# A change to a kernel

A Trainium2 kernel in raw Bass. Each change is traced through the code before it is run; then its result is given, and at the end why.

## The inputs

From the reference program:

~~~python
kernel_name = 'mk_hybrid_d2_jaxref_r8_ca6d5e'
~~~

The reference program's inputs, by name, type and shape:

~~~text
L0_attn_a_X: float32 [16, 256, 128]
L0_attn_a_W_q: float32 [128, 256]
L0_attn_a_W_k: float32 [128, 256]
L0_attn_a_W_v: float32 [128, 256]
L0_attn_a_W_o: float32 [256, 128]
L0_attn_a_lambda_q1: float32 [8, 16]
L0_attn_a_lambda_k1: float32 [8, 16]
L0_attn_a_lambda_q2: float32 [8, 16]
L0_attn_a_lambda_k2: float32 [8, 16]
L0_attn_a_rms_scale: float32 [32]
L0_attn_b_Wq: float32 [128, 128]
L0_attn_b_Wk: float32 [128, 128]
L0_attn_b_Wv: float32 [128, 128]
L0_attn_b_Wo: float32 [128, 128]
L0_ffn_gate_w: float32 [128, 8]
L0_ffn_gate_b: float32 [8]
L0_ffn_sh_w1: float32 [128, 512]
L0_ffn_sh_b1: float32 [512]
L0_ffn_sh_w2: float32 [512, 128]
L0_ffn_sh_b2: float32 [128]
L0_ffn_ew1: float32 [8, 128, 512]
L0_ffn_eb1: float32 [8, 512]
L0_ffn_ew2: float32 [8, 512, 128]
L0_ffn_eb2: float32 [8, 128]
L1_attn_a_Wq: float32 [128, 128]
L1_attn_a_bq: float32 [128]
L1_attn_a_Wk: float32 [128, 128]
L1_attn_a_bk: float32 [128]
L1_attn_a_Wv: float32 [128, 128]
L1_attn_a_bv: float32 [128]
L1_attn_b_gamma1: float32 [128]
L1_attn_b_W_in: float32 [384, 128]
L1_attn_b_conv_w: float32 [192, 1, 4]
L1_attn_b_conv_b: float32 [192]
L1_attn_b_W_gates: float32 [384, 192]
L1_attn_b_b_gates: float32 [384]
L1_attn_b_forget_base: float32 [192]
L1_attn_b_W_out: float32 [128, 192]
L1_attn_b_gamma2: float32 [128]
L1_attn_b_W_grow: float32 [512, 128]
L1_attn_b_W_shrink: float32 [128, 256]
L1_ffn_norm1_w: float32 [128]
L1_ffn_norm2_w: float32 [128]
L1_ffn_wq: float32 [128, 128]
L1_ffn_wk: float32 [128, 128]
L1_ffn_wv: float32 [128, 128]
L1_ffn_wo: float32 [128, 128]
L1_ffn_router_w: float32 [128, 8]
L1_ffn_sh_gate: float32 [128, 256]
L1_ffn_sh_up: float32 [128, 256]
L1_ffn_sh_down: float32 [256, 128]
L1_ffn_e_gate: float32 [8, 128, 256]
L1_ffn_e_up: float32 [8, 128, 256]
L1_ffn_e_down: float32 [8, 256, 128]
~~~

## The kernel

This version passes the check below. Parts that the changes do not touch are left out, as marked.

~~~python
from contextlib import ExitStack
import concourse.bass as bass
from concourse import mybir
F32 = mybir.dt.float32
F32R = mybir.dt.float32r
BF16 = mybir.dt.bfloat16
ALU = mybir.AluOpType
ACT = mybir.ActivationFunctionType
AX = mybir.AxisListType.X
P = 128
D = 128
SEQ = 256
NSEQ = 16
TPS = SEQ // P
BLK = 512
TPB = BLK // P
NBLK = NSEQ * SEQ // BLK
PAD = TPB
NT = NSEQ * TPS + 2 * PAD
E = 8
E_CONST = 2.718281828459045
BIG = 1e30
class Chain:
    def __init__(self, eng, sem, base):
        self.eng, self.sem, self.base, self.n = eng, sem, base, 0
    def __call__(self, ins):
        self.n += 1
        ins.then_inc(self.sem, 1)
        self.eng.wait_ge(self.sem, self.base + self.n)
# ... lines 30 to 32 left out
    def sb(self, name, shape, dt=F32):
        return self.ctx.enter_context(self.nc.sbuf_tensor(name, shape, dt))
    def bank(self, name, banks=1):
        return self.ctx.enter_context(self.nc.psum_tensor(name, [P, 512 * banks], F32))
    def sem(self, name):
        s = self.nc.alloc_semaphore(name)
        self.sems.append(s)
        return s
# ... lines 41 to 44 left out
def split_weights(nc, tag, parts, width):
# ... lines 46 to 51 left out
    with nc.Block() as block:
        @block.sync
        def _(sp):
            for n, (loads, _, _) in enumerate(parts):
# ... lines 56 to 62 left out
        def _(act):
            for n, (loads, high, _) in enumerate(parts):
# ... lines 65 to 67 left out
        def _(dve):
            for n, (loads, high, low) in enumerate(parts):
                dve.wait_ge(high_done, n + 1)
                dve.tensor_tensor(low, raw[:, n % RING, :], high.bitcast(F32), ALU.subtract).then_inc(low_done, 1)
    st.close()
def expert_stage(nc, tag, kind, G, w):
    X, ident, WH, WL = G["X"], G["ident"], G["WH"], G["WL"]
    gelu = kind == "gelu"
    SRC = X if gelu else G["Y"]
    EW = 1024 if gelu else 768
    CH = 4 if gelu else 2
    U = (E + 1) * CH
    R = 4 if gelu else 3
    HB = 4 if gelu else 2
# ... lines 82 to 85 left out
    sb, sem = (lambda n, s, d=F32: st.sb(f"{tag}_{n}", s, d)), (lambda n: st.sem(f"{tag}_{n}"))
# ... lines 87 to 93 left out
    xT = sb("xT", [P, BLK])
    xh = [sb(f"xh{k}", [P, BLK], F32R) for k in range(2)]
    xl = [sb(f"xl{k}", [P, BLK], F32R) for k in range(2)]
    lg, l2, o1, o2, cc, ex, sel, comb = [sb(n, [P, TPB, E]) for n in ("lg", "l2", "o1", "o2", "cc", "ex", "sel", "comb")]
    r1, r2, r3 = [sb(n, [P, TPB]) for n in ("r1", "r2", "r3")]
    rank = sb("rank", [P, TPB, E])
# ... lines 100 to 102 left out
    gwh = sb("gwh", [P, E], F32R)
    gwl = sb("gwl", [P, E], F32R)
    cTh = [sb(f"cTh{k}", [E, BLK], F32R) for k in range(2)]
    cTl = [sb(f"cTl{k}", [E, BLK], F32R) for k in range(2)]
    selr = sb("selr", [E, E, D])
# ... lines 108 to 114 stand in the diff
    gl = [sb(f"gl{k}", [P, BLK], F32R) for k in range(R)]
    if gelu:
        b1 = sb("b1", [P, (E + 1) * CH])
        b2 = sb("b2", [P, 1])
        gb = sb("gb", [P, E])
# ... lines 120 to 122 left out
    else:
        s32 = sb("s32", [P, 2, BLK])
        nw = sb("nw", [P, 1])
    hb = [st.bank(f"{tag}_hb{k}", 1 if gelu else 2) for k in range(HB)]
    outb = [st.bank(f"{tag}_out{k}") for k in range(2)]
    misc = st.bank(f"{tag}_misc")
    wbb = st.bank(f"{tag}_wbb")
    started = sem("started")
    consts_in, const_ready, split_ready = sem("consts_in"), sem("const_ready"), sem("split_ready")
    mv_ready, rstd_ready, xn_ready, xadd_done = sem("mv_ready"), sem("rstd_ready"), sem("xn_ready"), sem("xadd_done")
    xT_psum, xT32_ready, xhigh_ready, xT_ready = sem("xT_psum"), sem("xT32_ready"), sem("xhigh_ready"), sem("xT_ready")
    logits_psum, lx_ready, ex_ready, comb_ready = sem("logits_psum"), sem("lx_ready"), sem("ex_ready"), sem("comb_ready")
    combT_psum, chigh_ready, combT_ready = sem("combT_psum"), sem("chigh_ready"), sem("combT_ready")
# ... lines 136 to 141 stand in the diff
    NCONST = 4 if gelu else 2
    with nc.Block() as block:
        @block.sync
        def _(sp):
            sp.dma_start(gwr[:, :], w["gate_w"]).then_inc(consts_in, 16)
            if gelu:
# ... lines 148 to 150 left out
                sp.dma_start(gb[:, :], w["gate_b"].rearrange("(a e) -> a e", a=1).to_broadcast([P, E])).then_inc(consts_in, 16)
# ... lines 152 to 154 left out
        NCIN = 16 * (6 if gelu else 2)
        @block.gpsimd
        def _(pool):
            pool.memset(econst[:, :, :], E_CONST)
            pool.memset(epst[:, :], w["eps"])
            pool.memset(half[:, :], -0.5)
            for e in range(E):
                pool.memset(rank[:, :, e:e + 1], float(E - e))
            pool.memset(selr[:, :, :], 0.0).then_inc(const_ready, 1)
# ... lines 164 to 170 stand in the diff
                    ch(pool.tensor_tensor(rs2[:, :], mv[:, :, 1], epst[:, 0:mv.shape[1]], ALU.add))
                else:
                    ch(pool.tensor_tensor(rs[:, :], mv[:, :, 0], mv[:, :, 0], ALU.mult))
                    ch(pool.tensor_tensor(rs2[:, :], rs[:, :], mv[:, :, 1], ALU.add))
                    ch(pool.tensor_tensor(rs[:, :], rs2[:, :], epst[:, :], ALU.add))
                pool.tensor_tensor(rs[:, :], (rs2 if gelu else rs)[:, :], half[:, :], ALU.pow).then_inc(rstd_ready, 1)
                assert ch.n == NPOOL
# ... lines 178 to 191 stand in the diff
            act.wait_ge(started, 1)
            def turn(b):
                act.wait_ge(xT_psum, b + 1)
                if gelu:
                    act.activation(xT[:, :], misc[:, :], ACT.Identity).then_inc(xT32_ready, 1)
                else:
                    act.activation(xT[:, :], misc[:, :], ACT.Identity, scale=nw[:, :]).then_inc(xT32_ready, 1)
            def high(b, n):
                act.wait_ge(hid_done, b * U + n + 1 + HB)
                act.wait_ge(g_free, b * U + n + 1)
                act.activation(gh[n % R][:, :], g32[:, n % R, :], ACT.Identity).then_inc(hi_done, 1)
            def spread(b, e):
                act.wait_ge(wb_psum, b * E + e)
                act.wait_ge(out_free, b * (E + 1) + e - 1 + 2)
                act.activation(wbc[:, e % 2, :], wbb[:, :], ACT.Identity).then_inc(wb_copied, 1)
            turn(0)
            with act.Fori(0, NBLK // 2) as i:
                for p in range(2):
                    b = i * 2 + p
                    for n in range(U):
                        e, c = divmod(n, CH)
                        act.wait_ge(h_psum, b * U + n + 1)
                        if gelu:
                            act.wait_ge(g_free, b * U + n + 1)
                            act.activation(g32[:, n % R, :], hb[n % HB][:, :], ACT.Gelu_apprx_tanh, bias=b1[:, n:n + 1])
                            act.activation(gh[n % R][:, :], hb[n % HB][:, :], ACT.Gelu_apprx_tanh,
                                           bias=b1[:, n:n + 1]).then_inc(hid_done, 1)
                        else:
# ... lines 220 to 235 stand in the diff
            dve.tensor_copy(gwh[:, :], gwr[:, :])
            dve.tensor_copy(selE[:, :, :], selr[:, :, :]).then_inc(split_ready, 1)
            if gelu:
                dve.tensor_copy(eb2h[:, :], eb2r[:, :]).then_inc(split_ready, 1)
            dve.wait_ge(split_ready, 2 if gelu else 1)
            dve.tensor_tensor(gwl[:, :], gwr[:, :], gwh[:, :].bitcast(F32), ALU.subtract).then_inc(split_ready, 1)
            if gelu:
                dve.tensor_tensor(eb2l[:, :], eb2r[:, :], eb2h[:, :].bitcast(F32), ALU.subtract).then_inc(split_ready, 1)
            def stat(b):
                ch = Chain(dve, prep_chain, b * NPREP)
# ... lines 246 to 252 left out
            def norm(b):
                dve.wait_ge(rstd_ready, b + 1)
                for t in range(TPB):
                    if gelu:
                        last = dve.tensor_scalar(xn[:, t, :], SB_[:, b + 1, t, :], mv[:, t, 0:1], rs[:, t:t + 1], ALU.subtract, ALU.mult)
# ... lines 258 to 260 left out
            def split_x(b, q):
                dve.wait_ge(xT32_ready, b + 1)
                dve.tensor_copy(xh[q][:, :], xT[:, :]).then_inc(xhigh_ready, 1)
                dve.wait_ge(xhigh_ready, b + 1)
# ... lines 265 to 292 stand in the diff
                dve.wait_ge(ex_ready, b * k + 1)
                ch(dve.reduce_sum(r1[:, :], ex[:, :, :], AX))
                if gelu:
                    ch(dve.tensor_tensor(cc[:, :, :], ex[:, :, :], sel[:, :, :], ALU.mult))
                    ch(dve.reduce_sum(r2[:, :], cc[:, :, :], AX))
                    ch(dve.scalar_tensor_tensor(r3[:, :], r1[:, :], 1e-9, r2[:, :], ALU.mult, ALU.add))
                    ch(dve.reciprocal(r1[:, :], r3[:, :]))
                else:
# ... lines 301 to 312 stand in the diff
                dve.wait_ge(chigh_ready, b + 1)
                dve.tensor_tensor(cTl[q][:, :], misc[0:E, :], cTh[q][:, :].bitcast(F32), ALU.subtract).then_inc(combT_ready, 1)
            def spread(b, e):
                dve.wait_ge(wb_psum, b * E + e)
                dve.wait_ge(out_free, b * (E + 1) + e - 1 + 2)
                dve.tensor_copy(wbc[:, e % 2, :], wbb[:, :]).then_inc(wb_copied, 1)
            def combine(b, e, q):
                ob = b * (E + 1) + e
                dve.wait_ge(g_free, b * U + (e + 1) * CH + R)
                if e == 0:
                    if gelu:
                        ins = dve.tensor_scalar(acc[:, q, :], outb[(q + e) % 2][:, :], b2[:, :], None, ALU.add)
                    else:
# ... lines 326 to 336 stand in the diff
            def finish(k):
                dve.wait_ge(fin_psum, k + 1)
                if gelu:
                    dve.wait_ge(xadd_done, k + 1)
                dve.tensor_tensor(XB[:, k, :, :], XB[:, k, :, :], misc[:, :].rearrange("p (t d) -> p t d", d=D), ALU.add).then_inc(fin_done, 1)
            stat(0)
            norm(0)
# ... lines 344 to 349 stand in the diff
                    b = i * 2 + p
                    for n in range(U):
                        e, c = divmod(n, CH)
                        if gelu:
                            dve.wait_ge(hid_done, b * U + n + 1 + HB)
                            dve.tensor_tensor(gl[n % R][:, :], g32[:, n % R, :], gh[n % R][:, :].bitcast(F32), ALU.subtract).then_inc(lo_done, 1)
                            if c == 2 and e + 1 <= E:
                                spread(b, e + 1)
                            if c == 1 and e >= 1:
                                combine(b, e - 1, p)
                            at = {5: 0, 8: 1, 11: 2, 15: 3, 19: 4, 23: 5, 27: 6}.get(n)
                        else:
                            dve.wait_ge(silu_done, b * U + n + 1)
# ... lines 363 to 371 stand in the diff
                            stat(b + 1)
                        elif at == 2:
                            norm(b + 1)
                        elif at == 3:
                            split_x(b + 1, 1 - p)
                        elif at == 4:
                            route1(b + 1)
                        elif at == 5:
# ... lines 380 to 388 stand in the diff
            pe.wait_ge(split_ready, 4 if gelu else 2)
            pe.wait_ge(started, 1)
            def product(out, pairs, first=True, last=True):
                for k, (sh, sl, mh, ml) in enumerate(pairs):
                    pe.matmul(out, sh, mh, start=first and k == 0, stop=False)
# ... lines 394 to 396 left out
            def turn(b):
                pe.wait_ge(xn_ready, b + 1)
                for t in range(TPB):
                    last = pe.transpose(misc[:, t * P:(t + 1) * P], xn[:, t, :], ident[:, :])
                last.then_inc(xT_psum, 1)
            def route(b, q):
                pe.wait_ge(xT_ready, b + 1)
                for t in range(TPB):
                    c = slice(t * P, (t + 1) * P)
                    last = product(misc[:, t * E:(t + 1) * E], [(xh[q][:, c], xl[q][:, c], gwh[:, :], gwl[:, :])])
                last.then_inc(logits_psum, 1)
            def turn_comb(b):
                pe.wait_ge(comb_ready, b + 1)
                for t in range(TPB):
                    last = pe.transpose(misc[0:E, t * P:(t + 1) * P], comb[:, t, :], ident[:, :])
                last.then_inc(combT_psum, 1)
            def first(b, n, q):
                pe.wait_ge(hid_done, b * U + n + 1)
                e, c = divmod(n, CH)
                o = e * EW + c * P
                last = product(hb[n % HB][:, 0:512], [(WH[:, o:o + P], WL[:, o:o + P], xh[q][:, :], xl[q][:, :])])
                if not gelu:
                    o += CH * P
                    last = product(hb[n % HB][:, 512:1024], [(WH[:, o:o + P], WL[:, o:o + P], xh[q][:, :], xl[q][:, :])])
                last.then_inc(h_psum, 1)
            def second(b, n, q):
                e, c = divmod(n, CH)
                ob = b * (E + 1) + e
                o = outb[(q + e) % 2][:, :]
                if c == 0:
                    pe.wait_ge(out_free, ob + 1)
                pe.wait_ge(lo_done, b * U + n + 1)
                k = e * EW + (EW - CH * P) + c * P
                bias = gelu and e == 0 and c == 0
                if bias:
                    product(o, [(eb2h[:, :], eb2l[:, :], cTh[q][:, :], cTl[q][:, :])], True, False)
                last = product(o, [(WH[:, k:k + P], WL[:, k:k + P], gh[n % R][:, :], gl[n % R][:, :])],
                               c == 0 and not bias, c == CH - 1)
# ... lines 435 to 444 stand in the diff
            turn(0)
            route(0, 0)
            turn_comb(0)
            pe.wait_ge(combT_ready, 1)
            for n in range(LAG):
                first(0, n, 0)
            with pe.Fori(0, NBLK // 2) as i:
                for p in range(2):
                    b = i * 2 + p
                    for n in range(U):
                        e, c = divmod(n, CH)
                        if n + LAG < U:
                            first(b, n + LAG, p)
                        else:
                            first(b + 1, n + LAG - U, 1 - p)
# ... lines 460 to 466 stand in the diff
                            pe.wait_ge(fin_done, b + 1)
                            turn(b + 1)
                        elif at == 2:
# ... lines 470 to 476 stand in the diff
    G = {}
    G["X"] = ctx.enter_context(nc.sbuf_tensor("X", [P, NT, D], F32))
    G["Y"] = ctx.enter_context(nc.sbuf_tensor("Y", [P, NT, D], F32))
    G["ident"] = ctx.enter_context(nc.sbuf_tensor("ident", [P, P], F32))
# ... lines 481 to 537 left out
def attention_stage(nc, tag, kind, G, w):
# ... lines 539 to 557 left out
    sb, sem = (lambda n, s, d=F32: st.sb(f"{tag}_{n}", s, d)), (lambda n: st.sem(f"{tag}_{n}"))
# ... lines 559 to 571 left out
    V = [sb(f"V_{k}", [P, TPS, NV, OV]) for k in range(2)]
# ... lines 573 to 581 left out
    credit = sb("credit", [P, 16])
# ... lines 583 to 604 left out
    misc = st.bank(f"{tag}_misc")
# ... lines 606 to 615 left out
    QK = [f"QK{k}" for k in range(NTL)]
    free = [(1, 2), (1, 3)] + [(g, j) for g in (2, 3) for j in range(4)]
    at = {(0, 2): "ctxT", (0, 3): "y", (1, 0): "T"} | dict(zip(free, QK + ["V"]))
    before = ["T"] + QK + ["V", "mT"]
    order = []
    for g in range(NQ):
        order += [at[g, j] for j in range(QUAD) if (g, j) in at] + [f"mT{g}"]
    NM, N0 = len(order), len(before)
    lead = {n: k for k, n in enumerate(before)}
# ... lines 625 to 628 left out
    with nc.Block() as block:
        @block.sync
        def _(sp):
# ... lines 632 to 636 left out
            if diff:
                for k, name in enumerate(("lambda_q1", "lambda_q2", "lambda_k1", "lambda_k2")):
                    sp.dma_start(lamr[:, k, :], w[name].rearrange("h d -> (h d)").unsqueeze(0).to_broadcast([P, NV * DH])).then_inc(w_in, 16)
# ... lines 640 to 645 left out
        def _(pool):
# ... lines 647 to 658 left out
            pool.memset(credit[:, 15:16], 0.0).then_inc(c_pool, 1)
# ... lines 660 to 672 left out
            pool.memset(credit[:, 14:15], 0.0).then_inc(c_pool, 1)
# ... lines 674 to 677 left out
            def root(b):
                pool.wait_ge(mv_ready, b + 1)
                ch = Chain(pool, pool_chain, b * NROOT)
                ch(pool.tensor_tensor(rs2[:, :], mv[:, :, 1], epst[:, 0:mv.shape[1]], ALU.add))
                last = pool.tensor_tensor(rs[:, :], rs2[:, :], half[:, 0:TPS], ALU.pow)
                if full:
                    ch(last)
                    ch(pool.tensor_tensor(rs2[:, :], rs[:, :], rs[:, :], ALU.mult))
                    ch(pool.tensor_tensor(rs3[:, :], rs2[:, :], mv[:, :, 1], ALU.mult))
                    ch(pool.tensor_tensor(rs2[:, :], rs3[:, :], epsr[:, :], ALU.add))
                    last = pool.tensor_tensor(rs3[:, :], rs2[:, :], half[:, 0:TPS], ALU.pow)
                last.then_inc(rstd_ready, 1)
            def maxima(q):
                pool.wait_ge(s_free, 2 + (q + 1) * QUAD)
                pool.tensor_tensor(mh[:, :, :], mx[:, :, :], nil[:, :].rearrange("p (t j) -> p t j", t=TPS), ALU.add).then_inc(m_high, 1)
# ... lines 693 to 696 left out
                pool.tensor_tensor(padm[:, :, :, :, 3 * DH + 1], raw_m, src, ALU.subtract).then_inc(m_ready, 1)
            def head_root(k):
# ... lines 699 to 701 left out
                pool.tensor_tensor(sm2[:, :], sm[:, :], eps_dv[:, :], ALU.add).then_inc(ss_mean, 1)
# ... lines 703 to 722 left out
        def _(act):
            act.wait_ge(started, 1)
            def turned(m):
                act.wait_ge(misc_full, m + 1)
                act.activation(xT[:, :], misc[:, 0:SEQ], ACT.Identity, scale=insc[:, :] if full else 1.0).then_inc(misc_read, 1)
            def high(m, k, nqk):
                act.wait_ge(misc_full, m + 1)
                if k % 2:
                    act.activation(hi2[:, :], misc[:, :], ACT.Identity, bias=colc[:, 2:3]).then_inc(qk_high, 1)
                else:
                    act.activation(hi2[:, :], misc[:, :], ACT.Identity).then_inc(qk_high, 1)
# ... lines 734 to 748 left out
            def ctx_turned(m):
                act.wait_ge(misc_full, m + 1)
                act.activation(cT[:, :], misc[:, 0:NC * SEQ], ACT.Identity, scale=outsc[:, :] if diff else 1.0).then_inc(misc_read, 1)
# ... lines 752 to 774 left out
        def _(dve):
            for j, s in enumerate([s_free] * 2 + [t_free] * 4 + [p_free] * 4 + [o_free] * RO):
                dve.memset(credit[:, j:j + 1], 0.0).then_inc(s, 1)
# ... lines 778 to 793 left out
            dve.reduce_sum(rvec[:, :], rows[:, :, :], AX).then_inc(w_step, 1)
# ... lines 795 to 812 left out
            if diff:
                dve.tensor_tensor(lamp[:, :, :], lamr[:, 0:2, :], lamr[:, 2:4, :], ALU.mult).then_inc(w_step, 1)
                dve.wait_ge(w_step, 3)
                dve.reduce_sum(lams[:, :], lamp[:, :, :].rearrange("p a (h d) -> p (a h) d", d=DH), AX).then_inc(w_step, 1)
                dve.memset(wmap[:, :, 0:1], 1.0)
                dve.wait_ge(c_pool, 6)
                dve.tensor_tensor(lamp[:, 0, 0:NV], lame[:, NV:2 * NV], lame[:, 0:NV], ALU.subtract).then_inc(w_step, 1)
# ... lines 820 to 822 left out
            dve.memset(credit[:, 13:14], 0.0).then_inc(started, 1)
# ... lines 824 to 843 left out
            def split_x(b, m):
# ... lines 845 to 847 left out
                dve.tensor_tensor(xl[:, :], xT[:, :], xh[:, :].bitcast(F32), ALU.subtract).then_inc(xT_ready, 1)
            def stack(b, m, k, q):
                dve.wait_ge(qk_high, b * NTL + k + 1)
                n, c = k % 2, slice((k // 2) * 512, (k // 2 + 1) * 512)
                dve.scalar_tensor_tensor((KS if n else Q1)[q][:, c], hi2[:, :].bitcast(F32), colc[:, n:n + 1], misc[:, :], ALU.mult, ALU.add).then_inc(misc_read, 1)
            def top(hg, j):
                dve.wait_ge(s_psum, hg + 1)
                dve.reduce_max(mx[:, :, j], sbank[j % 2][:, :].rearrange("p (t k) -> p t k", t=TPS), AX).then_inc(s_free, 1)
            def with_max(m, g, q):
                dve.wait_ge(misc_full, m + 1)
                c = slice(g * QT * SEQ, (g + 1) * QT * SEQ)
                dve.tensor_tensor(Q2[g % 2][:, :], Q1[q][:, c].bitcast(F32), misc[:, 0:QT * SEQ], ALU.add).then_inc(misc_read, 1)
            def normalise(k):
# ... lines 861 to 863 left out
                if not diff:
                    dve.tensor_tensor(ctx[:, :, :].rearrange("p t (h d) -> p t h d", d=DV), O[:, :, :, 0:DV],
                                      rec[:, :, :].unsqueeze(3).to_broadcast([P, TPS, NMAP, DV]), ALU.mult).then_inc(ctx_ready, 1)
# ... lines 867 to 873 left out
                dve.reduce_sum(ss[:, :], T2[:, 0, :, :], AX).then_inc(ss_ready, 1)
            def normalise2(k):
                if diff:
                    dve.wait_ge(rr_ready, k + 1)
                    dve.tensor_tensor(ctx[:, :, :].rearrange("p t (h d) -> p (t h) d", d=DV), Dd[:, :, :, :].rearrange("p t h d -> p (t h) d"),
                                      rr[:, :].unsqueeze(2).to_broadcast([P, TPS * NV, DV]), ALU.mult).then_inc(ctx_ready, 1)
            def split_ctx(k, m):
# ... lines 881 to 883 left out
                dve.tensor_tensor(cTl[:, :], cT[:, :], cTh[:, :].bitcast(F32), ALU.subtract).then_inc(cT_ready, 1)
            def add_y(k, m, q):
                dve.wait_ge(misc_full, m + 1)
                y = misc[:, 0:SEQ].rearrange("p (t d) -> p t d", d=D)
                if full:
                    dve.tensor_tensor(YS[:, k + S0 - 1, :, :], y, xhat[:, q, :, :], ALU.add).then_inc(misc_read, 1)
                    dve.wait_ge(misc_read, m + 1)
                    dve.memset(credit[:, 12:13], 0.0).then_inc(y_done, 1)
                else:
                    dve.tensor_tensor(XS[:, k + S0 - 1, :, :], XS[:, k + S0 - 1, :, :], y, ALU.add).then_inc(misc_read, 1)
# ... lines 894 to 1062 left out
def single_head_stage(nc, tag, G, w):
# ... lines 1064 to 1068 left out
    sb, sem = (lambda n, s, d=F32: st.sb(f"{tag}_{n}", s, d)), (lambda n: st.sem(f"{tag}_{n}"))
# ... lines 1070 to 1076 left out
    QT, KT, V = [sb(f"QT{k}", [P, SEQ]) for k in range(2)], [sb(f"KT{k}", [P, SEQ]) for k in range(2)], [sb(f"V{k}", [P, TPS, D]) for k in range(2)]
    m, nm, rsum, rinv = sb("m", [P, TPS]), sb("nm", [P, TPS]), sb("rsum", [P, TPS]), sb("rinv", [P, TPS])
    Pm, PT = sb("Pm", [P, TPS, SEQ]), sb("PT", [P, TPS, SEQ])
    xb, qkb, vb, scb, ptb, ob = [st.bank(f"{tag}_{n}") for n in ("xb", "qkb", "vb", "scb", "ptb", "ob")]
# ... lines 1081 to 1083 left out
    with nc.Block() as block:
        @block.sync
        def _(sp):
# ... lines 1087 to 1090 left out
            sp.dma_start(bv[:, :], w["bv"].unsqueeze(0).to_broadcast([P, D])).then_inc(w_in, 16)
        @block.gpsimd
        def _(pool):
# ... lines 1094 to 1096 left out
            def root(b):
                pool.wait_ge(mv_ready, b + 1)
                pool.tensor_tensor(rs2[:, :], mv[:, :, 1], epst[:, 0:mv.shape[1]], ALU.add).then_inc(var_ready, 1)
                pool.wait_ge(var_ready, b + 1)
                pool.tensor_tensor(rs[:, :], rs2[:, :], half[:, :], ALU.pow).then_inc(rstd_ready, 1)
# ... lines 1102 to 1130 left out
        def _(dve):
# ... lines 1132 to 1147 left out
            def values(b, q):
                dve.wait_ge(v_psum, b + 1)
                dve.tensor_tensor(V[q][:, :, :], vb[:, 0:SEQ].rearrange("p (t d) -> p t d", d=D),
                                  bv[:, :].unsqueeze(1).to_broadcast([P, TPS, D]), ALU.add).then_inc(v_ready, 1)
# ... lines 1152 to 1156 left out
            with dve.Fori(0, NSEQ // 2) as i:
                for p in range(2):
                    b = i * 2 + p
                    dve.wait_ge(s_psum, b + 1)
                    dve.reduce_max(m[:, :], scb[:, :].rearrange("p (t k) -> p t k", t=TPS), AX).then_inc(m_ready, 1)
# ... lines 1162 to 1213 left out
HC = HID // 2
CONV = 4
def recurrence_in_stage(nc, tag, G, w):
# ... lines 1217 to 1222 left out
    sb, sem = (lambda n, s, d=F32: st.sb(f"{tag}_{n}", s, d)), (lambda n: st.sem(f"{tag}_{n}"))
    spare, credit = sb("spare", [P, 1]), sb("credit", [P, 2])
    epst = sb("epst", [P, 4])
    stats, mv, half = sb("stats", [P, TPB, 6]), sb("mv", [P, TPB, 2]), sb("half", [P, TPB])
    rs, r2, r3, rq = [sb(n, [P, TPB]) for n in ("rs", "r2", "r3", "rq")]
# ... lines 1228 to 1233 left out
    with nc.Block() as block:
# ... lines 1235 to 1239 left out
        def _(pool):
# ... lines 1241 to 1244 left out
            def root(b):
                pool.wait_ge(mv_ready, b + 1)
                ch = Chain(pool, pool_chain, b * 4)
                ch(pool.tensor_tensor(r2[:, :], mv[:, :, 1], epst[:, 0:mv.shape[1]], ALU.add))
                ch(pool.tensor_tensor(rs[:, :], r2[:, :], half[:, :], ALU.pow))
                ch(pool.tensor_tensor(r3[:, :], rs[:, :], rs[:, :], ALU.mult))
                ch(pool.tensor_tensor(r2[:, :], r3[:, :], mv[:, :, 1], ALU.mult))
                pool.tensor_tensor(rq[:, :], r2[:, :], half[:, :], ALU.pow).then_inc(rstd_ready, 1)
# ... lines 1253 to 1268 left out
        def _(dve):
# ... lines 1270 to 1292 left out
            for k, s in enumerate((gate_done, v_done)):
                dve.memset(credit[:, k:k + 1], 0.0).then_inc(s, 1)
# ... lines 1295 to 1318 left out
def recurrence_stage(nc, tag, G, w):
# ... lines 1320 to 1324 left out
    sb, sem = (lambda n, s, d=F32: st.sb(f"{tag}_{n}", s, d)), (lambda n: st.sem(f"{tag}_{n}"))
# ... lines 1326 to 1329 left out
    credit = sb("credit", [HC, 6])
    eps2 = sb("eps2", [HC, 1])
    ex, al, be, t1, xg, hh = [sb(n, [HC, 4 if n == "ex" else 2, BLK]) for n in ("ex", "al", "be", "t1", "xg", "hh")]
    gb = [st.bank(f"{tag}_g{k}") for k in range(4)]
    yb = st.bank(f"{tag}_y")
    w_in, prep, vc_step, vc_ready, g_psum, ex_ready, sg_step, sg_ready = [sem(n) for n in ("w_in", "prep", "vc_step", "vc_ready", "g_psum", "ex_ready", "sg_step", "sg_ready")]
    al_ready, one_ready, be_step, be_ready, xi_ready, xg_ready, h_ready, gh_ready, y_psum, y_done = [sem(n) for n in ("al_ready", "one_ready", "be_step", "be_ready", "xi_ready", "xg_ready", "h_ready", "gh_ready", "y_psum", "y_done")]
    with nc.Block() as block:
# ... lines 1338 to 1350 left out
        def _(act):
            act.wait_ge(prep, 1)
            act.activation(sp_[:, 0:2], fb[:, :], ACT.Abs).then_inc(prep, 1)
            act.wait_ge(prep, 2)
            act.activation(sp_[:, 2:4], sp_[:, 0:2], ACT.Exp, scale=-1.0).then_inc(prep, 1)
            act.wait_ge(prep, 3)
            act.activation(sp_[:, 0:2], sp_[:, 2:4], ACT.Ln, bias=eps[:, 1:2]).then_inc(prep, 1)
            with act.Fori(0, NBLK) as b:
# ... lines 1359 to 1363 left out
                last.then_inc(ex_ready, 1)
# ... lines 1365 to 1376 left out
        def _(dve):
            for k, s in enumerate((xi_ready, h_ready, ex_ready, y_psum, y_done, al_ready)):
                dve.memset(credit[:, k:k + 1], 0.0).then_inc(s, 1)
# ... lines 1380 to 1382 left out
            dve.tensor_scalar(nbg[:, :], bg[:, :], -1.0, None, ALU.mult).then_inc(prep, 1)
            dve.wait_ge(prep, 4)
            dve.tensor_scalar(ca[:, :], fb[:, :], 0.0, None, ALU.max).then_inc(vc_step, 1)
            dve.wait_ge(vc_step, 1)
            dve.tensor_tensor(ca[:, :], ca[:, :], sp_[:, 0:2], ALU.add).then_inc(vc_step, 1)
# ... lines 1388 to 1402 left out
            with dve.Fori(0, NBLK) as b:
                dve.wait_ge(xi_ready, b + 1)
                conv(b)
                dve.wait_ge(ex_ready, b + 2)
                dve.tensor_scalar(ex[:, :, :], ex[:, :, :], 1.0, None, ALU.add).then_inc(sg_step, 1)
# ... lines 1408 to 1410 left out
                dve.tensor_scalar(t1[:, :, :], t1[:, :, :], -1.0, 1.0, ALU.mult, ALU.add).then_inc(one_ready, 1)
# ... lines 1412 to 1424 left out
                dve.tensor_tensor(YB[:, b + 1, :, :], YB[:, b + 1, :, :], yb[:, :].rearrange("p (t d) -> p t d", d=D), ALU.add).then_inc(y_done, 1)
        @block.tensor
        def _(pe):
            pe.wait_ge(w_in, 96)
            with pe.Fori(0, NBLK) as b:
                pe.wait_ge(vc_ready, b + 1)
                pe.wait_ge(ex_ready, b + 1)
# ... lines 1432 to 1442 left out
def gated_mlp_stage(nc, tag, G, w):
# ... lines 1444 to 1447 left out
    sb, sem = (lambda n, s, d=F32: st.sb(f"{tag}_{n}", s, d)), (lambda n: st.sem(f"{tag}_{n}"))
    spare, credit = sb("spare", [P, 1]), sb("credit", [P, 2])
    stats, mv, half = sb("stats", [P, TPB, 6]), sb("mv", [P, TPB, 2]), sb("half", [P, TPB])
    rs, r2, r3 = [sb(n, [P, TPB]) for n in ("rs", "r2", "r3")]
# ... lines 1452 to 1454 left out
    xb, ob = st.bank(f"{tag}_xb"), st.bank(f"{tag}_ob")
# ... lines 1456 to 1458 left out
    with nc.Block() as block:
# ... lines 1460 to 1465 left out
        def _(pool):
            pool.memset(half[:, :], -0.5).then_inc(half_set, 1)
            pool.wait_ge(half_set, 1)
            def root(b):
                pool.wait_ge(mv_ready, b + 1)
                ch = Chain(pool, pool_chain, b * 2)
                ch(pool.tensor_tensor(r2[:, :], mv[:, :, 0], mv[:, :, 0], ALU.mult))
                ch(pool.tensor_tensor(r3[:, :], r2[:, :], mv[:, :, 1], ALU.add))
                pool.tensor_tensor(rs[:, :], r3[:, :], half[:, :], ALU.pow).then_inc(rstd_ready, 1)
                pool.tensor_tensor(XB[:, b + 1, :, :], XB[:, b + 1, :, :], YB[:, b + 1, :, :], ALU.add).then_inc(x_added, 1)
# ... lines 1476 to 1489 left out
        def _(dve):
# ... lines 1491 to 1509 left out
            def add(b):
                dve.wait_ge(o_psum, b + 1)
                dve.wait_ge(x_added, b + 1)
                dve.tensor_tensor(XB[:, b + 1, :, :], XB[:, b + 1, :, :], ob[:, :].rearrange("p (t d) -> p t d", d=D), ALU.add).then_inc(x_done, 1)
            for k, s in enumerate((m_ready, x_done)):
                dve.memset(credit[:, k:k + 1], 0.0).then_inc(s, 1)
# ... lines 1516 to 1590 left out
~~~

## The check

Each version is built for the chip and then run in the instruction-level simulator with its race detector on. The run must end, and the outputs must be finite and agree with the reference within bounds. A version can fail by a data race, a semaphore race, a deadlock, NaN or inf, wrong values, a read of memory that it has not written, or a refusal by the build. The simulator fills memory that was never written with NaN and refuses most reads of bytes that still belong to an earlier tile. The race detector takes semaphore waits and drains, with what follows from them, as order. Queue order serves between TensorE's matmuls and transposes, except in the row-tile case below; on another engine it does not order a compute instruction's write after an earlier compute instruction's read, whatever the distance. It also counts as data races, when nothing orders them, two engines on one PSUM bank and 32-partition quadrant, reads included; two matmuls from different row tiles of one tiling mode into one bank and quadrant; and two Pool instructions in which different Q7 cores both read or both write the same 16 partitions, the cores being counted from each operand's start partition. A wait on an engine's compute instruction covers its earlier compute instructions. Most reads of SBUF or PSUM bytes last written under another tensor's name are refused, padding included.

## Change 1, to the kernel above

~~~diff
--- before.py
+++ after.py
@@ -108,7 +108,7 @@
     selE = sb("selE", [E, E, D], F32R)
     wbc = sb("wbc", [P, 2, BLK])
     acc = sb("acc", [P, 2, BLK])
-    tmp = sb("tmp", [P, BLK])
+    tmp = sb("tmp", [P, 2, BLK])
     credit = sb("credit", [P, 16])
     g32 = sb("g32", [P, R, BLK])
     gh = [sb(f"gh{k}", [P, BLK], F32R) for k in range(R)]
@@ -136,6 +136,7 @@
     prep_chain, pool_chain = sem("prep_chain"), sem("pool_chain")
     h_psum, silu_done, hid_done, hi_done, lo_done, g_free = [sem(n) for n in ("h_psum", "silu_done", "hid_done", "hi_done", "lo_done", "g_free")]
     wb_psum, wb_copied, out_free, acc_step = [sem(n) for n in ("wb_psum", "wb_copied", "out_free", "acc_step")]
+    tmp_ready = sem("tmp_ready")
     fin_psum, fin_done = sem("fin_psum"), sem("fin_done")
     NPREP = 19 if gelu else 20
     NPOOL = 1 if gelu else 3
@@ -164,7 +165,7 @@
             pool.wait_ge(const_ready, 1)
             pool.affine_select(out=selr[:, :, :], in_=selr[:, :, :], compare_op=ALU.not_equal, fill=1.0, base=0,
                                pattern=[[-1, E], [0, D]], channel_multiplier=1).then_inc(const_ready, 1)
-            def prep(b):
+            def root(b):
                 pool.wait_ge(mv_ready, b + 1)
                 ch = Chain(pool, pool_chain, b * NPOOL)
                 if gelu:
@@ -178,14 +179,34 @@
                 if gelu:
                     pool.wait_ge(xn_ready, b + 1)
                     pool.tensor_tensor(XB[:, b + 1, :, :], XB[:, b + 1, :, :], xn[:, :, :], ALU.add).then_inc(xadd_done, 1)
+            def exponentials(b, steps):
                 k = 1 if gelu else 2
-                for j in range(k):
+                for j in steps:
                     pool.wait_ge(lx_ready, b * k + j + 1)
                     pool.tensor_tensor(ex[:, :, :], econst[:, :, :], l2[:, :, :], ALU.pow).then_inc(ex_ready, 1)
             pool.memset(spare2[:, :], 0.0).then_inc(xadd_done, 1)
-            prep(0)
-            with pool.Fori(0, NBLK) as b:
-                prep(b + 1)
+            root(0)
+            exponentials(0, range(1 if gelu else 2))
+            if gelu:
+                with pool.Fori(0, NBLK) as b:
+                    root(b + 1)
+                    exponentials(b + 1, range(1))
+                return
+            def accumulate(b, e, q):
+                pool.wait_ge(tmp_ready, b * E + e + 1)
+                pool.tensor_tensor(acc[:, q, :], acc[:, q, :], tmp[:, e % 2, :], ALU.add).then_inc(acc_step, 1)
+            with pool.Fori(0, NBLK // 2) as i:
+                for p in range(2):
+                    b = i * 2 + p
+                    accumulate(b - 1, E, 1 - p)
+                    root(b + 1)
+                    for e in range(1, E):
+                        accumulate(b, e, p)
+                        if e == 3:
+                            exponentials(b + 1, [0])
+                        elif e == 4:
+                            exponentials(b + 1, [1])
+            accumulate(NBLK - 1, E, 1)
         @block.scalar
         def _(act):
             act.wait_ge(consts_in, NCIN)
@@ -220,16 +241,19 @@
                             act.activation(s32[:, n % 2, :], hb[n % HB][:, 0:512], ACT.Silu).then_inc(silu_done, 1)
                             if n >= 1:
                                 high(b, n - 1)
-                            if c == 1 and e + 1 <= E:
-                                spread(b, e + 1)
-                        if n == (13 if gelu else 6):
+                            if c == 1 and e >= 1:
+                                spread(b, e)
+                        if n == (13 if gelu else 8):
                             turn(b + 1)
                     if not gelu:
                         high(b, U - 1)
         @block.vector
         def _(dve):
-            for j, s in enumerate([hid_done] * HB + [g_free] * R + [out_free] * 2 + [wb_copied, acc_step]):
+            for j, s in enumerate([hid_done] * HB + [g_free] * R + [out_free] * (2 if gelu else 1) + [wb_copied] + [acc_step] * (1 if gelu else 2)):
                 dve.memset(credit[:, j:j + 1], 0.0).then_inc(s, 1)
+            if not gelu:
+                dve.memset(outb[1][:, :], 0.0)
+                dve.memset(wbc[:, 0, :], 0.0)
             dve.memset(acc[:, :, :], 0.0).then_inc(started, 1)
             dve.wait_ge(consts_in, NCIN)
             dve.wait_ge(const_ready, 2)
@@ -265,28 +289,33 @@
                 dve.tensor_tensor(xl[q][:, :], xT[:, :], xh[q][:, :].bitcast(F32), ALU.subtract).then_inc(xT_ready, 1)
             def bc(a):
                 return a.unsqueeze(2).to_broadcast([P, TPB, E])
-            def route1(b):
-                ch = Chain(dve, prep_chain, b * NPREP + 1)
-                dve.wait_ge(logits_psum, b + 1)
-                lp = misc[:, 0:TPB * E].rearrange("p (t e) -> p t e", e=E)
-                if gelu:
-                    ch(dve.tensor_tensor(lg[:, :, :], lp, gb[:, :].unsqueeze(1).to_broadcast([P, TPB, E]), ALU.add))
-                else:
-                    ch(dve.tensor_copy(lg[:, :, :], lp))
-                ch(dve.reduce_max(r1[:, :], lg[:, :, :], AX))
-                dve.tensor_tensor(l2[:, :, :], lg[:, :, :], bc(r1[:, :]), ALU.subtract).then_inc(lx_ready, 1)
-                ch(dve.tensor_tensor(cc[:, :, :], lg[:, :, :], bc(r1[:, :]), ALU.is_equal))
-                ch(dve.tensor_tensor(o1[:, :, :], cc[:, :, :], rank[:, :, :], ALU.mult))
-                ch(dve.reduce_max(r2[:, :], o1[:, :, :], AX))
-                ch(dve.tensor_tensor(cc[:, :, :], o1[:, :, :], bc(r2[:, :]), ALU.is_equal))
-                ch(dve.scalar_tensor_tensor(o2[:, :, :], cc[:, :, :], -3e38, lg[:, :, :], ALU.mult, ALU.add))
-                ch(dve.reduce_max(r1[:, :], o2[:, :, :], AX))
-                ch(dve.tensor_tensor(o1[:, :, :], o2[:, :, :], bc(r1[:, :]), ALU.is_equal))
-                ch(dve.tensor_tensor(o2[:, :, :], o1[:, :, :], rank[:, :, :], ALU.mult))
-                ch(dve.reduce_max(r2[:, :], o2[:, :, :], AX))
-                ch(dve.tensor_tensor(o1[:, :, :], o2[:, :, :], bc(r2[:, :]), ALU.is_equal))
-                ch(dve.tensor_tensor(sel[:, :, :], o1[:, :, :], cc[:, :, :], ALU.add))
-                assert ch.n == 13
+            def route1(b, first=1, last=13):
+                if first == 1:
+                    ch = Chain(dve, prep_chain, b * NPREP + 1)
+                    dve.wait_ge(logits_psum, b + 1)
+                    lp = misc[:, 0:TPB * E].rearrange("p (t e) -> p t e", e=E)
+                    if gelu:
+                        ch(dve.tensor_tensor(lg[:, :, :], lp, gb[:, :].unsqueeze(1).to_broadcast([P, TPB, E]), ALU.add))
+                    else:
+                        ch(dve.tensor_copy(lg[:, :, :], lp))
+                    ch(dve.reduce_max(r1[:, :], lg[:, :, :], AX))
+                    dve.tensor_tensor(l2[:, :, :], lg[:, :, :], bc(r1[:, :]), ALU.subtract).then_inc(lx_ready, 1)
+                    ch(dve.tensor_tensor(cc[:, :, :], lg[:, :, :], bc(r1[:, :]), ALU.is_equal))
+                    ch(dve.tensor_tensor(o1[:, :, :], cc[:, :, :], rank[:, :, :], ALU.mult))
+                if first <= 5 and last >= 8:
+                    ch = Chain(dve, prep_chain, b * NPREP + 5)
+                    ch(dve.reduce_max(r2[:, :], o1[:, :, :], AX))
+                    ch(dve.tensor_tensor(cc[:, :, :], o1[:, :, :], bc(r2[:, :]), ALU.is_equal))
+                    ch(dve.scalar_tensor_tensor(o2[:, :, :], cc[:, :, :], -3e38, lg[:, :, :], ALU.mult, ALU.add))
+                    ch(dve.reduce_max(r1[:, :], o2[:, :, :], AX))
+                if last == 13:
+                    ch = Chain(dve, prep_chain, b * NPREP + 9)
+                    ch(dve.tensor_tensor(o1[:, :, :], o2[:, :, :], bc(r1[:, :]), ALU.is_equal))
+                    ch(dve.tensor_tensor(o2[:, :, :], o1[:, :, :], rank[:, :, :], ALU.mult))
+                    ch(dve.reduce_max(r2[:, :], o2[:, :, :], AX))
+                    ch(dve.tensor_tensor(o1[:, :, :], o2[:, :, :], bc(r2[:, :]), ALU.is_equal))
+                    ch(dve.tensor_tensor(sel[:, :, :], o1[:, :, :], cc[:, :, :], ALU.add))
+                    assert ch.n == 5
             def route2(b):
                 ch = Chain(dve, prep_chain, b * NPREP + 14)
                 k = 1 if gelu else 2
@@ -301,12 +330,18 @@
                     ch(dve.reciprocal(r2[:, :], r1[:, :]))
                     ch(dve.tensor_tensor(cc[:, :, :], ex[:, :, :], bc(r2[:, :]), ALU.mult))
                     dve.tensor_tensor(l2[:, :, :], cc[:, :, :], bc(r2[:, :]), ALU.subtract).then_inc(lx_ready, 1)
-                    dve.wait_ge(ex_ready, b * k + 2)
+                    return
+                dve.tensor_tensor(comb[:, :, :], cc[:, :, :], bc(r1[:, :]), ALU.mult).then_inc(comb_ready, 1)
+                assert ch.n == NPREP - 14
+            def route3(b):
+                if not gelu:
+                    ch = Chain(dve, prep_chain, b * NPREP + 17)
+                    dve.wait_ge(ex_ready, b * 2 + 2)
                     ch(dve.tensor_tensor(cc[:, :, :], ex[:, :, :], sel[:, :, :], ALU.mult))
                     ch(dve.reduce_sum(r2[:, :], cc[:, :, :], AX))
                     ch(dve.reciprocal(r1[:, :], r2[:, :]))
-                dve.tensor_tensor(comb[:, :, :], cc[:, :, :], bc(r1[:, :]), ALU.mult).then_inc(comb_ready, 1)
-                assert ch.n == NPREP - 14
+                    dve.tensor_tensor(comb[:, :, :], cc[:, :, :], bc(r1[:, :]), ALU.mult).then_inc(comb_ready, 1)
+                    assert ch.n == NPREP - 17
             def split_comb(b, q):
                 dve.wait_ge(combT_psum, b + 1)
                 dve.tensor_copy(cTh[q][:, :], misc[0:E, :]).then_inc(chigh_ready, 1)
@@ -326,11 +361,15 @@
                         ins = dve.tensor_copy(acc[:, q, :], outb[(q + e) % 2][:, :])
                     ins.then_inc(out_free, 1)
                 else:
-                    dve.wait_ge(acc_step, b * E + e)
+                    dve.wait_ge(acc_step, b * E + e + (0 if gelu else 1))
                     dve.wait_ge(wb_copied, b * E + e + 1)
-                    dve.tensor_tensor(tmp[:, :], outb[(q + e) % 2][:, :], wbc[:, e % 2, :], ALU.mult).then_inc(out_free, 1)
+                    dve.tensor_tensor(tmp[:, e % 2, :], outb[(q + e) % 2][:, :], wbc[:, e % 2, :], ALU.mult).then_inc(out_free, 1)
+                    if not gelu:
+                        dve.wait_ge(out_free, ob + 1 + 2)
+                        dve.memset(credit[:, 14:15], 0.0).then_inc(tmp_ready, 1)
+                        return
                     dve.wait_ge(out_free, ob + 1 + 2)
-                    dve.tensor_tensor(acc[:, q, :], acc[:, q, :], tmp[:, :], ALU.add).then_inc(acc_step, 1)
+                    dve.tensor_tensor(acc[:, q, :], acc[:, q, :], tmp[:, e % 2, :], ALU.add).then_inc(acc_step, 1)
             def low(b, n):
                 dve.wait_ge(hi_done, b * U + n + 1)
                 dve.tensor_tensor(gl[n % R][:, :], g32[:, n % R, :], gh[n % R][:, :].bitcast(F32), ALU.subtract).then_inc(lo_done, 1)
@@ -344,6 +383,7 @@
             split_x(0, 0)
             route1(0)
             route2(0)
+            route3(0)
             split_comb(0, 0)
             with dve.Fori(0, NBLK // 2) as i:
                 for p in range(2):
@@ -363,9 +403,11 @@
                             dve.tensor_tensor(g32[:, n % R, :], s32[:, n % 2, :], hb[n % HB][:, 512:1024], ALU.mult).then_inc(hid_done, 1)
                             if n >= 1:
                                 low(b, n - 1)
-                            if c == 1 and e >= 1:
-                                combine(b, e - 1, p)
-                            at = {2: 0, 3: 1, 5: 2, 7: 3, 9: 4, 10: 5, 13: 6}.get(n)
+                            if n == 1:
+                                combine(b - 1, E, 1 - p)
+                            elif c == 0 and e >= 2:
+                                combine(b, e - 2, p)
+                            at = {4: 0, 2: 1, 5: 2, 8: 3, 10: 7, 11: 8, 12: 9, 13: 5, 16: 10}.get(n)
                         if at == 0:
                             finish(b)
                         elif at == 1:
@@ -380,9 +422,22 @@
                             route2(b + 1)
                         elif at == 6:
                             split_comb(b + 1, 1 - p)
-                    if not gelu:
+                        elif at == 7:
+                            route1(b + 1, 1, 4)
+                        elif at == 8:
+                            route1(b + 1, 5, 8)
+                        elif at == 9:
+                            route1(b + 1, 9, 13)
+                        elif at == 10:
+                            route3(b + 1)
+                    if gelu:
+                        combine(b, E, p)
+                    else:
                         low(b, U - 1)
-                    combine(b, E, p)
+                        combine(b, E - 1, p)
+                        split_comb(b + 1, 1 - p)
+            if not gelu:
+                combine(NBLK - 1, E, 1)
             finish(NBLK)
         @block.tensor
         def _(pe):
@@ -435,10 +490,12 @@
                 last.then_inc(g_free, 1)
             def spread(b, e, q):
                 pe.wait_ge(wb_copied, b * E + e)
+                if e == 1 and not gelu:
+                    pe.wait_ge(combT_ready, b + 1)
                 pe.matmul(wbb[:, :], selE[:, e - 1, :], cTh[q][:, :], start=True, stop=False)
                 pe.matmul(wbb[:, :], selE[:, e - 1, :], cTl[q][:, :], start=False, stop=True).then_inc(wb_psum, 1)
             def finish(k, q):
-                pe.wait_ge(acc_step, k * E + 1)
+                pe.wait_ge(acc_step, k * E + (1 if gelu else 3))
                 for t in range(TPB):
                     last = pe.transpose(misc[:, t * P:(t + 1) * P], acc[:, q, t * P:(t + 1) * P], ident[:, :])
                 last.then_inc(fin_psum, 1)
@@ -460,7 +517,7 @@
                         second(b, n, p)
                         if c == (1 if gelu else 0) and e + 1 <= E:
                             spread(b, e + 1, p)
-                        at = ({4: 0, 12: 1, 17: 2, 25: 3} if gelu else {1: 0, 5: 1, 8: 2, 12: 3}).get(n)
+                        at = ({4: 0, 12: 1, 17: 2, 25: 3} if gelu else {2: 0, 5: 1, 7: 2, 15: 3}).get(n)
                         if at == 0:
                             finish(b, 1 - p)
                         elif at == 1:
@@ -470,7 +527,8 @@
                             route(b + 1, 1 - p)
                         elif at == 3:
                             turn_comb(b + 1)
-                    pe.wait_ge(combT_ready, b + 2)
+                    if gelu:
+                        pe.wait_ge(combT_ready, b + 2)
             finish(NBLK, 1)
     st.close()
 def make_globals(nc, ctx):
~~~

### Trace

**Step 1. Hunks, in order.**
- `tmp` becomes `[P, 2, BLK]`; semaphore `tmp_ready` is new.
- Pool: `prep` splits into `root` and `exponentials`. For the non-gelu kind, a new `accumulate` on Pool adds `tmp[:, e % 2, :]` into `acc[:, q, :]` and increments `acc_step`.
- ACT: `spread(b, e)` moves to c == 1, e >= 1 (n = 2e+1); `turn` moves to n = 8.
- DVE start: non-gelu has one `out_free` credit and two `acc_step` credits, and clears `outb[1]` and `wbc[:, 0, :]`.
- `route1` is cut into three parts; `route3` is taken out of `route2`.
- `combine`: the `acc_step` threshold gains 1 for non-gelu. The add is replaced by a credit memset that increments `tmp_ready`.
- DVE schedule: `combine(b - 1, E, 1 - p)` at n = 1, `combine(b, e - 2)` at n = 2e, E-1 and `split_comb` at the block's end.
- PE: `combT_ready` wait in `spread`, `finish` threshold `k*E + 3`, new `at` map, end-of-block wait only for gelu.

**Step 2. Chain numbers.** Do the split routes still match NPREP = 20? `route1` part 1 has base +1 and 4 links (lg, r1, cc, o1), reaching +5. Part 2 has 4, reaching +9. Part 3 has 5, reaching +14, so `assert ch.n == 5` holds. `route2` has 3 links, to +17; `route3` has 3, to +20, and the assert of 20-17 = 3 holds. The gelu `route2` keeps 5 links with NPREP 19. The build passes these.

**Step 3. First trip of the virtual combine.** `combine(-1, 8, 1)` waits `g_free` >= -18+18+3 = 3 (three credits), `acc_step` >= 1 (two credits) and `wb_copied` >= 1 (one credit). It reads `outb[(1+8)%2]` = `outb[1]` and `wbc[:, 0, :]`. Were these written? Both memsets precede, and later DVE self-waits such as `dve.wait_ge(split_ready, 1)` cover them. The result is `tmp[0]` = 0. `out_free` goes 1 to 2, and the wait is ob+1+2 = 2. `tmp_ready` becomes 1, which Pool's `accumulate(-1, 8, 1)` awaits.

**Step 4. `out_free`.** After combine index ob = 9b+e the value is ob+3. PE's `second` waits ob+1, so combine ob-2 has freed that bank. For ob = 0 the credit serves; for ob = 1 it is the virtual combine's read of `outb[1]`. ACT's `spread(b, e)` waits 9b+e+1, that is combine(b, e-2), the last reader of `wbc[e % 2]` or later. PSUM use is ordered here.

**Step 5. `acc_step` and `tmp` slots.** With two credits and the virtual add, the value after add (b, e) is 8b+e+3. `combine(b, e)` waits 8b+e+1, which is add (b, e-2), the last reader of `tmp[e % 2]`. Trips: (0,1) needs 2, the credits; (0,2) needs 3, the virtual add; (7,5) needs 62, add (7,3). PE `finish(k)` waits 8k+3, add (k-1, 8); the last is 131 = 3+128. These counts are right.

**Step 6. Can the stage stall?** PE n = 14 spreads e = 8 and waits for copy 7, at ACT n = 15. ACT needs high(14) and combine 5 (DVE n = 14), both reachable; LAG is left out, and these waits assume `first` runs at least one step ahead. PE n = 15 waits `comb_ready` from DVE n = 16, whose `first(16)` needs LAG >= 1. Pool goes through adds 1 to 3, first exponential (lx from DVE n = 10), add 4 (n = 12), second exponential (lx from n = 13), add 5 (n = 14). DVE combine 5 asks only for add 3 and combine 6 for add 4. No cycle shows.

**Step 7. `misc` and combT.** PE finish at n = 2 overwrites `misc` after split_comb read it: PE's `spread` with e == 1 at n = 0 waited `combT_ready` b+1. PE turn waits `fin_done`; route at n = 7 waits `xT_ready`, after ACT's read at n = 8; `turn_comb` waits `comb_ready`, after route1's read. Closed by those waits.

**Step 8. Neighbours of the added Pool add.** Consecutive non-virtual adds in a block are
`pool.tensor_tensor(acc[:, q, :], acc[:, q, :], tmp[:, e % 2, :], ALU.add).then_inc(acc_step, 1)`.
Each reads and writes the same 2 KiB per partition of `acc[:, q, :]`. What orders add (0,2) after add (0,1)? Its only wait is `tmp_ready` >= 3, raised by DVE after combine (0,2). That combine waited `acc_step` >= 3. The value 3 is two credits plus the virtual add; add (0,1) raises it to 4. DVE's other waits there are `wb_copied` from ACT, `g_free` from PE and its own `out_free`. Does one of them carry add (0,1)? PE waits on `acc_step` only in `finish`, at 3 in this block, and ACT never waits on it. So nothing carries it.

**Step 9. Does Pool queue order help?** Both adds are elementwise on the same partitions, so each Q7 core serves its own share. The Trainium skill's GPSIMD page warns about another core's partitions in consecutive Pool instructions, and says completion does not hold back the next instruction. The check is stricter: away from TensorE, queue order does not order a compute instruction's write after an earlier compute instruction's read. Add (0,1) reads `acc[:, 0, :]` and add (0,2) writes it. Before the change DVE did the adds and `acc_step` >= b*E+e meant the previous add was complete; the new threshold reaches only to add e-2. Middle trip: add (7,5) waits for combine (7,5), which required 62, while add (7,4) gives 63. Adds 3 and 4 have an exponential between them, but its `lx_ready` wait does not cover add 3 either. Pool's own dependent pairs elsewhere use `Chain`; `accumulate` has no such wait.

**Step 10. Other acc accesses.** DVE's `tensor_copy` into `acc[:, q, :]` at e == 0 follows `fin_psum` of the previous block, which follows PE's read and Pool's last add. Pool's read after the copy is covered by `tmp_ready`. These are ordered. `credit[:, 14:15]` is rewritten only after a wait on a later DVE instruction. Doubling `tmp` adds 2 KiB; the total cannot be formed.

**Step 11. Weighing.** Counts, banks and progress hold on the printed lines. The remaining fault is the unordered pair of in-place Pool adds on `acc`, present in every non-gelu block starting with adds 1 and 2 of block 0. The arithmetic would probably be right in practice, so the forecast is a data race report, not wrong values. The doubt is whether the detector orders same-core Pool accesses.

Verdict before the run: it fails with a data race (chance of passing: 21 in 100).

### Result

The version failed with a data race.

~~~text
RaceCondition: Single-core race (core 0)
READ(F3_acc) without proper synchronization with prior op WRITE(F3_acc) which is Pool instruction #1051, but this READ is only synchronized with Pool instructions through #1050.
Prior Instruction I-11159 :  PL TensorTensor wait:S[F3_tmp_ready]>=R[Pool_tmp_11156] out=[dt.float32@F3_acc_set:[[1024, 128], [1, 512]]] in=[dt.float32@F3_acc_set:[[1024, 128], [1, 512]], dt.float32@F3_tmp_set+512:[[1024, 128], [1, 512]]] op=AluOpType.add  update:S[F3_acc_step]++1
Current Instruction I-11163 :  PL TensorTensor wait:S[F3_tmp_ready]>=R[Pool_tmp_11160] out=[dt.float32@F3_acc_set:[[1024, 128], [1, 512]]] in=[dt.float32@F3_acc_set:[[1024, 128], [1, 512]], dt.float32@F3_tmp_set:[[1024, 128], [1, 512]]] op=AluOpType.add  update:S[F3_acc_step]++1
~~~

## Trying a fix

Step 8 found this: in `accumulate`, I-11163 (slot `tmp` 0) reads `acc` written by I-11159 (slot `F3_tmp_set+512`, Pool #1051), yet is ordered only through #1050. The repair makes each add wait for its predecessor, `acc_step` >= b*E + e + 2, in the helper all the adds share.

~~~diff
--- before.py
+++ after.py
@@ -194,4 +194,5 @@
                 return
             def accumulate(b, e, q):
+                pool.wait_ge(acc_step, b * E + e + 2)
                 pool.wait_ge(tmp_ready, b * E + e + 1)
                 pool.tensor_tensor(acc[:, q, :], acc[:, q, :], tmp[:, e % 2, :], ALU.add).then_inc(acc_step, 1)
~~~

After add (b, e) `acc_step` is 8b+e+3, so 8b+e+2 is exactly the preceding add. The virtual add needs 2, the credits; (0,1) needs 3, the virtual add; the last needs 130. Each add depends only on earlier work, so no cycle arises. A second fault among the moved routing pieces or left-out lines remains the main risk. Chance of passing: 84 in 100.

The patched version passed the check.

The pass confirms that proving the previous add closes the race, and the patched version was not run on a chip. The wait cures the fault. It gives up only the start of an add before its predecessor has completed; the two slots of `tmp` and the move to Pool stay. The forecast's "the last needs 130" is false: `NBLK` is 8, so `accumulate(7, 8, 1)` waits for 66.

## Why change 1 failed

The rule comes from the check: away from `TensorE`, queue order does not order an in-place update after the one before it, so a wait or a drain has to cover that earlier instruction. Before the change DVE made the adds, and `acc_step` >= b*E + e against one credit proved add e-1.

Harm on a chip is unsettled. The Trainium skill's GPSIMD page warns of partitions that a different core wrote, while here each core rereads its own.

The trace in hindsight. Step 8 decided it, and its counts hold. Step 9 extended it with right counts, 62 required against 63 after add (7,4), but block 7 is the last of the 8 blocks, not a middle trip. Its sentence that Pool's dependent pairs elsewhere use `Chain` is too wide: `root` in `single_head_stage` waits on `var_ready`, and the `affine_select` on `selr` follows a wait on `const_ready`.

One number in step 5 is false. `NBLK` is 16 * 256 // 512 = 8, so the last `finish` is `finish(8)` and waits for 67 = 3 + 64, not 131. The threshold 8k+3 is right, and the verdict does not rest on the slip.

Step 9 spoke of a write after an earlier read, while the message reports a read after the write; both lie in the same in-place pair. The result settles the doubt of step 11: the detector does not order same-core Pool accesses by queue. Step 6 rested on the left-out `LAG`, and step 10 could not form the space total. The patched version's pass, with the same schedule and one more wait, bears out both for this check.

To carry over. When an in-place accumulation runs on Pool, or on another engine than TensorE, behind a double-buffered temporary, check that a wait or a drain proves the previous add (e-1) and not only the add that freed the slot (e-2).
